# Patch-token encoder with multi-head attention between two mixture-of-experts layers

A Trainium2 kernel in raw Bass, and a series of changes to it. Each change is traced through the code, then its result is given.

The kernel normalises and projects image patches, applies a gated mixture of experts, then 32 attention heads (`NH`), then a second mixture, and stores the tokens three times. In attention the PE writes scores for row maxima into banks 0 and 1 some steps ahead (`LEAD`), and `vector` reduces them, counting in `max_done`. The negated maxima are transposed through bank 0 (`max_turn`), copied to `mT`, and sent by `sync` through DRAM into rows 96 and 97 of `Qs`, so that `score_tile` gives scores with the maximum already subtracted. `scalar` takes the exponent and copies the context to `CT`, the PE projects it, `vector` divides and `pool` sums the heads of a group. Every handover between engines is a counted semaphore; head slots of `Qs`, `Ks`, `XVs` and `VBs` are reused every four heads.

## The inputs

The reference program's inputs, by name, type and shape:

~~~text
x: float32 [4, 3, 224, 224]
L0_tok_ln1_g: float32 [192]
L0_tok_ln1_b: float32 [192]
L0_tok_W1: float32 [192, 64]
L0_tok_b1: float32 [64]
L0_tok_ln2_g: float32 [64]
L0_tok_ln2_b: float32 [64]
L0_tok_Wp1: float32 [64, 64]
L0_tok_bp1: float32 [64]
L0_tok_lnp_g: float32 [64]
L0_tok_lnp_b: float32 [64]
L0_tok_Wp2: float32 [64, 64]
L0_tok_bp2: float32 [64]
L0_attn_wq: float32 [64, 64]
L0_attn_wk: float32 [64, 64]
L0_attn_wv: float32 [64, 64]
L0_attn_wa: float32 [64, 128]
L0_attn_wg: float32 [64, 64]
L0_attn_wo: float32 [64, 64]
L0_attn_gn_weight: float32 [64]
L0_attn_gn_bias: float32 [64]
L0_attn_bias: float32 [64]
L0_ffn_sW1: float32 [64, 64]
L0_ffn_sb1: float32 [64]
L0_ffn_sW2: float32 [64, 128]
L0_ffn_sb2: float32 [128]
L0_ffn_sW3: float32 [128, 64]
L0_ffn_sb3: float32 [64]
L0_ffn_eW1: float32 [4, 64, 128]
L0_ffn_eb1: float32 [4, 128]
L0_ffn_eW2: float32 [4, 128, 64]
L0_ffn_eb2: float32 [4, 64]
L0_ffn_eW3: float32 [4, 64, 64]
L0_ffn_eb3: float32 [4, 64]
L0_ffn_gW: float32 [64, 4]
L0_ffn_gb: float32 [4]
L1_attn_Q: float32 [8, 32, 64]
L1_attn_K: float32 [8, 32, 64]
L1_attn_VO: float32 [8, 64, 64]
L1_ffn_router_w: float32 [8, 64]
L1_ffn_w1: float32 [8, 64, 64]
L1_ffn_b1: float32 [8, 64]
L1_ffn_w2: float32 [8, 64, 64]
L1_ffn_b2: float32 [8, 64]
~~~

## The kernel

This version passes the check below. Parts that the changes do not touch are left out, as marked.

~~~python
from contextlib import ExitStack
import numpy as np
import concourse.bass as bass
from concourse import mybir
from concourse.alu_op_type import AluOpType as ALU
F32 = mybir.dt.float32
F32R = mybir.dt.float32r
ACT = mybir.ActivationFunctionType
AX = mybir.AxisListType
B, C, IMG, PS = 4, 3, 224, 8
NP = IMG // PS
TOK = NP * NP
HALF = TOK // 2
HCOL = NP // 2
D = 64
FEAT = C * PS * PS
KF = FEAT // 2
REP = 3
EPS = 1e-5
T = 112
NT = TOK // T
HEADS, R = 8, 32
HG = 4
NH = B * HEADS
TURN = 0
LEAD = 15
E0, E1 = 4, 8
GT = 98
NGT = HALF // GT
HROWS = 98
GROUPS = 7
class Tally:
    def __init__(self, start=0):
        self.n, self.reg = start, 0
    def one(self):
        self.n += 1
        return 1
    def now(self):
        return self.reg + self.n
    def next(self):
        return self.reg + self.n + 1
def repeat(engine, start, stop, per, body):
    before = {t: t.n for t in per}
    with engine.Fori(start, stop) as i:
        for t, k in per.items():
            t.reg = (i - start) * k if start else i * k
        body(i)
        for t, k in per.items():
            assert t.n - before[t] == k, (t.n - before[t], k)
    for t, k in per.items():
        t.n, t.reg = before[t] + k * (stop - start), 0
TABLE_A = [("ident", 128), ("center", 128), ("mean", 128), ("w1", 2 * D), ("wp1", 128), ("wp2", 128),
           ("wg", 128), ("wo", 128), ("sw1", 128), ("ew1", E0 * 2 * 128), ("ew2", E0 * D),
           ("ew3", E0 * 128), ("sw2", 2 * 128), ("sw3", D), ("gw", 2 * E0), ("eb3", 128),
           ("sel0", E0 * 128), ("gb", 2 * E0), ("idx0", E0),
           ("qk", 2 * 2 * 2 * 128), ("vo", HEADS * D), ("fold", D), ("e63", 1),
           ("ln1_g", 2), ("ln1_b", 2), ("b1", 1), ("ln2_g", 1), ("ln2_b", 1), ("bp1", 1),
           ("lnp_g", 1), ("lnp_b", 1), ("bp2", 1), ("gn_w", 1), ("gn_b", 1), ("abias", 1),
           ("sb1", 1), ("eb1", E0), ("sb2", 1), ("eb2", E0), ("sb3", 1)]
TABLE_B = [("ident", 128), ("center", 128), ("mean", 128), ("router", 2 * E1), ("mw1", E1 * 128),
           ("mw2", E1 * 128), ("mb2", 128), ("sel1", E1 * 128), ("idx1", E1), ("mb1", E1)]
def columns(table):
    at, out = 0, {}
    for name, n in table:
        out[name] = (at, at + n)
        at += n
    return out, at
COLS_A, WIDTH_A = columns(TABLE_A)
COLS_B, WIDTH_B = columns(TABLE_B)
def build(nc, x, table_a, table_b, out):
    ctx = ExitStack()
    with ctx:
        def sem(name):
            return ctx.enter_context(nc.semaphore(name))
        def sb(stack, name, shape, dt=F32):
            return stack.enter_context(nc.sbuf_tensor(name, shape, dt))
        wb = sb(ctx, "wb", [128, WIDTH_B])
        H = sb(ctx, "H", [128, B, HALF])
        xhat = sb(ctx, "xhat", [128, B, HALF])
        eps = sb(ctx, "eps", [128, 1])
        VB = sb(ctx, "VB", [128, HEADS, 2 * D + 2])
        XV = sb(ctx, "XV", [T, B, NT, D])
        reg1 = ExitStack()
        X = sb(reg1, "X", [T, C, PS, IMG])
# ... lines 85 to 103 left out
        QKH = sb(reg1, "QKH", [128, 2, B * 2, TOK], F32R)
        QKL = sb(reg1, "QKL", [128, 2, B * 2, TOK], F32R)
# ... lines 106 to 109 left out
        XF = sb(reg2, "XF", [D, B, TOK])
# ... lines 111 to 116 left out
        PT = sb(reg2, "PT", [T, 2, TOK])
        CT = sb(reg2, "CT", [128, 4 * T])
# ... lines 119 to 124 left out
        OUT = sb(reg2, "OUT", [T, 2 * B, NT * D])
# ... lines 126 to 134 left out
        OT = sb(reg1, "OT", [T, 2, 4, 128])
        reg1.close()
        row_store = [nc.dram_tensor(f"row_store{n}", (2, TOK), F32, kind="Internal").ap() for n in range(4)]
        P = ctx.enter_context(nc.psum_tensor("P", [128, 8, 512], F32))
        def bank(n, w=HALF):
            return P[:, n, 0:w]
        def A(name, rows=128):
            lo, hi = COLS_A[name]
            return wa[0:rows, lo:hi]
        def Bt(name, rows=128):
            lo, hi = COLS_B[name]
            return wb[0:rows, lo:hi]
        def col(name, n=0, rows=128):
            lo = COLS_A[name][0] + n
            return wa[0:rows, lo:lo + 1]
        def square_buf(S):
            return sqm if S == 5 else sq
        def rstd_buf(S):
            return rsm if S == 5 else rs
        TOK2, POOL3, GATE, MOE0, ATT, MOE1 = range(6)
        pixels_in, wa_in, wb_in = sem("pixels_in"), sem("wa_in"), sem("wb_in")
# ... lines 156 to 173 left out
        rows_out = sem("rows_out")
        max_full, max_done, mhl_ready = sem("max_full"), sem("max_done"), sem("mhl_ready")
        turn_full, turn_done = sem("turn_full"), sem("turn_done")
        st_full, exp_done, av_done, ctx_done = sem("st_full"), sem("exp_done"), sem("av_done"), sem("ctx_done")
        proj_full, proj_done = sem("proj_full"), sem("proj_done")
        sums, join_full = sem("sums"), sem("join_full")
        out_full, out_copied, stored = sem("out_full"), sem("out_copied"), [sem(f"stored{b}") for b in range(B)]
        block = ctx.enter_context(nc.Block())
        H_AFTER = {GATE: 0, MOE0: B, ATT: 2 * B, MOE1: 3 * B}
# ... lines 183 to 198 left out
                            n += 1
                    index["s1", b] = n
                    n += 1
            base = n
            for b in range(B + 1):
                if b >= 1:
                    index["wT1", b - 1] = n
                    n += 1
                if b < B:
                    for e in range(E1):
                        index["g1", b, e] = n
                        n += 1
            return index, base
        HID, HID1 = hid_index()
        @block.sync
        def _(sync):
            for b in range(B):
                sync.dma_start(X[NP * b:NP * (b + 1), :, :, :].rearrange("i c p w -> i c (p w)"),
                               x[b].rearrange("c (i p) w -> i c (p w)", p=PS)).then_inc(pixels_in, 16)
            sync.dma_start(wb[:, :], table_b).then_inc(wb_in, 16)
            for b in range(B):
                sync.wait_ge(normed, 4 * ATT + b + 1)
                for h in range(2):
                    sync.dma_start(XF[:, b, h * HALF:(h + 1) * HALF],
                                   xhat[h * D:(h + 1) * D, b, :]).then_inc(xf_in[b], 16)
            sync.wait_ge(slots_set, 1)
            def fill(i, b, group, s):
                rows = slice(s * R, (s + 1) * R)
                for dst, src in ((Qs[0:R, s, :], QKH[rows, 0, i, :]), (Qs[R:2 * R, s, :], QKH[rows, 0, i, :]),
                                 (Qs[2 * R:3 * R, s, :], QKL[rows, 0, i, :]),
                                 (Ks[0:R, s, :], QKH[rows, 1, i, :]), (Ks[R:2 * R, s, :], QKL[rows, 1, i, :]),
                                 (Ks[2 * R:3 * R, s, :], QKH[rows, 1, i, :])):
                    sync.dma_start(dst.bitcast(F32), src.bitcast(F32)).then_inc(slot_in[s], 16)
                sync.dma_start(XVs[:, s, :], XV[:, b, :, :].rearrange("p t d -> p (t d)")).then_inc(slot_in[s], 16)
                sync.dma_start(VBs[:, s, :], VB[:, group * 4 + s, :]).then_inc(slot_in[s], 16)
            def max_rows(i, s):
                sync.wait_ge(turn_done, 4 * i + s + 1)
                n = 4 * i + s
                sync.dma_start(row_store[s].rearrange("r (t c) -> (r t) c", c=T), mT[:, :].bitcast(F32)).then_inc(rows_out, 16)
                sync.wait_ge(rows_out, 16 * n + 16)
                sync.dma_start(Qs[96:98, s, :].bitcast(F32), row_store[s]).then_inc(mrow_in[s], 16)
            for s in range(4):
                fill(0, 0, 0, s)
            max_rows(0, 0)
            max_rows(0, 1)
            def heads(i, b, group):
                for s in range(4):
                    max_rows(i + (s >= 2), (s + 2) % 4)
                    sync.wait_ge(proj_full, 4 * i + s + 1)
                    fill(i + 1, b, group, s)
            def image(b):
                heads(2 * b, b, 1)
                heads(2 * b + 1, b + 1, 0)
            repeat(sync, 0, B - 1, {}, image)
            heads(2 * B - 2, B - 1, 1)
            for s in range(2, 4):
                max_rows(2 * B - 1, s)
            rows = out.rearrange("b (k i j) d -> b k i j d", k=REP, i=NP)
            for b in range(B):
                sync.wait_ge(out_copied, 2 * (b + 1))
                for k in range(REP):
                    for h in range(2):
                        for jj in range(4):
                            nct = 4 if jj < 2 else 3
                            dst = rows[b, k, :, :, :][:, h * HCOL + jj:h * HCOL + min(jj + 4 * (nct - 1) + 1, HCOL):4, :]
                            sync.dma_start(dst, OT[jj * NP:(jj + 1) * NP, b % 2, 0:nct, h * D:(h + 1) * D]).then_inc(stored[b], 16)
            for b in range(B):
                sync.wait_ge(stored[b], 16 * REP * 8)
        @block.scalar
        def _(scalar):
            scalar.dma_start(wa[:, :], table_a).then_inc(wa_in, 16)
            steps = Tally()
            def deviations(g, p):
                scalar.wait_ge(stats_ready, g + 1)
                nc.scalar.activation(sd[:, p, :], mv[:, p, :, 1], ACT.Sqrt, bias=eps[0:T, :]).then_inc(sd_ready, 1)
            def turned_patches(g, p):
                scalar.wait_ge(turned, g + 1)
                for k in range(2):
                    nc.scalar.activation(xT[:, p, k, :], P[0:KF, 2 * p + k, 0:4 * T], ACT.Identity,
                                         bias=col("ln1_b", k, KF), scale=col("ln1_g", k, KF)).then_inc(xT_ready, 1)
            def tokens_out(g, p):
                scalar.wait_ge(patch_full, g + 1)
                nc.scalar.activation(
                    state.rearrange("p b (j i) -> p b j i", i=NP)[:, :, bass.ds(2 * g, 2), :].rearrange("p b j i -> p j b i"),
                    P[:, 4 + p, 0:2 * T].rearrange("p (j b i) -> p j b i", j=2, b=B), ACT.Identity,
                    bias=col("b1")).then_inc(t0_done, 1)
            scalar.wait_ge(eps_set, 1)
            scalar.wait_ge(wa_in, 16)
            deviations(0, 0)
            deviations(1, 1)
            turned_patches(0, 0)
            def cycle(g, p):
                deviations(g + 1, 1 - p)
                turned_patches(g, p)
                tokens_out(g - 1, 1 - p)
            def two(i):
                cycle(2 * i + 1, 1)
                cycle(2 * i + 2, 0)
            repeat(scalar, 0, 2, {}, two)
            cycle(5, 1)
# ... lines 299 to 301 left out
            def norm(S):
                for b in range(B):
                    scalar.wait_ge(centred, 4 * S + b + 1)
                    nc.scalar.activation(square_buf(S)[:, b, :], bank(b), ACT.Square).then_inc(squared, 1)
                for b in range(B):
                    scalar.wait_ge(var_full, 4 * S + b + 1)
                    nc.scalar.activation(rstd_buf(S)[:, b, :], bank(4 + b), ACT.Ln, bias=eps[:, :]).then_inc(act_step, steps.one())
                for b in range(B):
                    scalar.wait_ge(act_step, steps.now() - (B - 1 - b))
                    nc.scalar.activation(rstd_buf(S)[:, b, :], rstd_buf(S)[:, b, :], ACT.Exp, scale=-0.5).then_inc(rstd_ready, 1)
# ... lines 312 to 328 left out
            def exponents(gate, n):
                src, dst = (gate.dif, gate.ex) if n == 0 else (gate.d21, gate.e21)
                nc.scalar.activation(dst, src, ACT.Exp).then_inc(expo_out, 1)
            def hidden(key, dst, func, bias=None, rows=128, width=HALF):
                k = HID[key]
                scalar.wait_ge(hid_full, k + 1)
                nc.scalar.activation(dst, P[0:rows, k % 4, 0:width], func, **({} if bias is None else dict(bias=bias)))\
                  .then_inc(hid_done, 1)
            for b in range(B + 1):
# ... lines 338 to 349 left out
                if b < B:
                    for e in range(E0):
                        for h in range(2):
                            hidden(("l1", b, e, h), h1[:, e, h, :], ACT.Relu, col("eb1", e))
                            if b == 0 and e == 0 and h == 0:
                                scalar.wait_ge(expo_in, 1)
                                exponents(gate0, 0)
# ... lines 357 to 368 left out
            def exp_tile(k, p, first):
                scalar.wait_ge(st_full, k + 1)
                if not first:
                    scalar.wait_ge(av_done, k - 1)
                nc.scalar.activation(PT[:, p, :].rearrange("p (c n) -> p c n", c=2), P[0:T, 2 + 2 * p:4 + 2 * p, 0:HALF],
                                     ACT.Exp, scale=float(D) ** -0.5).then_inc(exp_done, 1)
            def context_out(n, first):
                scalar.wait_ge(av_done, 7 * n + 7)
                if not first:
                    scalar.wait_ge(proj_full, n)
                nc.scalar.activation(CT[:, :], P[:, 6, 0:4 * T], ACT.Copy).then_inc(ctx_done, 1)
            def four_heads(i, first=False):
                for s in range(4):
                    for u in range(NT):
                        n, step = 4 * i + s, 7 * s + u
                        exp_tile(7 * n + u, step % 2, first and step < 2)
                        if u == 0 and not (first and s == 0):
                            context_out(n - 1, first and s == 1)
            four_heads(0, True)
            repeat(scalar, 1, 8, {}, four_heads)
            context_out(NH - 1, False)
            norm(MOE1)
            scalar.wait_ge(expo_in, 3)
# ... lines 392 to 408 left out
        def _(pool):
            def heads(i, first=False):
                for s in range(1, 4):
                    pool.wait_ge(proj_done, 4 * i + s + 1)
                    if not (first and s == 1):
                        pool.wait_ge(sums, 3 * i + s - 1)
                    nc.gpsimd.tensor_tensor(OUT[:, i, :], OUT[:, i, :], part[:, s % 2, :], ALU.add).then_inc(sums, 1)
            heads(0, True)
            repeat(pool, 1, 2 * B, {}, heads)
        @block.tensor
        def _(pe):
            def mm(dst, lhsT, rhs, start=True, stop=True, **more):
                return nc.tensor.matmul(dst, lhsT, rhs, start=start, stop=stop, **more)
            pe.wait_ge(wa_in, 16)
            for h in range(2):
                last = mm(P[h * D:(h + 1) * D, 7, 0:HEADS * D], A("fold", D), A("vo", D))
            last.then_inc(vo_full, 1)
            def turn(g, p):
                pe.wait_ge(xn_ready, g + 1)
                for q in range(4):
                    for k in range(2):
                        last = nc.tensor.transpose(P[0:KF, 2 * p + k, q * T:(q + 1) * T], xn[:, p, q, k * KF:(k + 1) * KF],
                                                   A("ident", T)[:, 0:T])
                last.then_inc(turned, 1)
            def project(g, p):
                pe.wait_ge(xT_ready, 2 * g + 2)
                w1 = A("w1", KF).rearrange("p (k d) -> p k d", k=2)
                for k in range(2):
                    for h in range(2):
                        last = mm(P[h * D:(h + 1) * D, 4 + p, 0:2 * T], w1[:, k, :], xT[:, p, k, 2 * T * h:2 * T * (h + 1)],
                                  k == 0, k == 1)
                last.then_inc(patch_full, 1)
            turn(0, 0)
            def two(i):
                turn(2 * i + 1, 1)
                project(2 * i, 0)
                turn(2 * i + 2, 0)
                project(2 * i + 1, 1)
            repeat(pe, 0, 3, {}, two)
            project(6, 0)
            def norm(S, src, source, count):
                for b in range(B):
                    pe.wait_ge(source, count(b))
                    mm(bank(b), Bt("center"), src[:, b, :]).then_inc(centred, 1)
                for b in range(B):
                    pe.wait_ge(squared, 4 * S + b + 1)
                    mm(bank(4 + b), Bt("mean"), square_buf(S)[:, b, :]).then_inc(var_full, 1)
# ... lines 456 to 474 left out
            def logits(weights, E, S):
                pe.wait_ge(normed, 4 * S + B)
                for b in range(B):
                    for ct in range(NGT):
                        at = (b * NGT + ct) * 2 * E
                        last = mm(P[0:GT, 4, at:at + 2 * E], xhat[:, b, ct * GT:(ct + 1) * GT], weights)
                last.then_inc(logits_full, 1)
            def bank_of(key, first):
                k = HID[key]
                if k - 4 >= first:
                    pe.wait_ge(hid_done, k - 3)
                return k % 4
            def gate_rows(key, wsp, b, first):
                n = bank_of(key, first)
                for ct in range(NGT):
                    last = nc.tensor.transpose(P[0:96, n, ct * GT:(ct + 1) * GT], wsp[:, b * NGT + ct, :].bitcast(F32),
                                               Bt("ident", GT)[:, 0:GT])
                last.then_inc(hid_full, 1)
# ... lines 493 to 496 left out
            def first_layer(b):
                for e in range(E0):
                    for h in range(2):
                        mm(bank(bank_of(("l1", b, e, h), 0)), ew1[:, e, h, :], xhat[:, b, :]).then_inc(hid_full, 1)
                mm(bank(bank_of(("s1", b), 0)), A("sw1"), xhat[:, b, :]).then_inc(hid_full, 1)
            def broadcast_gate(sel, rows, n):
                if n >= 2:
                    pe.wait_ge(wbc_done, n - 1)
                mm(bank(5 + n % 2), sel, rows).then_inc(wbc_full, 1)
# ... lines 506 to 533 left out
                    if e + 2 < E0:
                        broadcast_gate(sel0r[:, e + 2, :], wT0[:, :], E0 * b + e + 2)
                    pe.wait_ge(wbc_done, E0 * b + e + 1)
                    last = mm(bank(7), ew3[:, e, :], h2[:, e, :], False, e == E0 - 1, skip_group_check=True)
                last.then_inc(moe_full, 1)
            norm(ATT, H, h_ready, lambda b: B + b + 1)
            qk = A("qk").rearrange("p (q g h n) -> p q g h n", q=2, g=2, h=2)
            for b in range(B):
                pe.wait_ge(normed, 4 * ATT + b + 1)
                for k in range(8):
                    if 8 * b + k >= 4:
                        pe.wait_ge(qk_lo, 8 * b + k - 3)
                    elif b == 0:
                        pe.wait_ge(normed, 4 * ATT + B)
                    mm(bank(k % 4), qk[:, k // 4, k // 2 % 2, k % 2, :], xhat[:, b, :]).then_inc(qk_full, 1)
                pe.wait_ge(xf_in[b], 32)
                for t in range(NT):
                    last = nc.tensor.transpose(P[0:T, 4 + b, t * D:(t + 1) * D], XF[:, b, t * T:(t + 1) * T],
                                               A("ident", D)[:, 0:D])
                last.then_inc(xv_full, 1)
            pe.wait_ge(xv_done, B)
            pe.wait_ge(qk_lo, 8 * B)
            def max_tile(i, s, t, c, first=False):
                if t == 0 and c == 0:
                    pe.wait_ge(slot_in[s], 128 * (i + 1))
                if not first:
                    pe.wait_ge(max_done, 14 * (4 * i + s) + 2 * t + c - 1)
                mm(P[0:T, c, 0:HALF], Qs[0:96, s, t * T:(t + 1) * T], Ks[0:96, s, c * HALF:(c + 1) * HALF]).then_inc(max_full, 1)
            def max_turn(i, s):
                pe.wait_ge(mhl_ready, 4 * i + s + 1)
                nc.tensor.transpose(P[0:2 * NT, 0, 0:T], mhl[:, :].bitcast(F32), Bt("ident", T)[:, 0:T]).then_inc(turn_full, 1)
            def score_tile(i, s, u, p, first):
                k = 7 * (4 * i + s) + u
                if u == 0:
                    pe.wait_ge(mrow_in[s], 16 * (i + 1))
                if not first:
                    pe.wait_ge(exp_done, k - 1)
                for c in range(2):
                    last = mm(P[0:T, 2 + 2 * p + c, 0:HALF], Ks[:, s, u * T:(u + 1) * T], Qs[:, s, c * HALF:(c + 1) * HALF])
                last.then_inc(st_full, 1)
            def context_tile(i, s, u, p, first):
                n = 4 * i + s
                if u == 0:
                    if not first:
                        pe.wait_ge(ctx_done, n)
                pe.wait_ge(exp_done, 7 * n + u + 1)
                tiles = PT[:, p, :].rearrange("p (t c) -> p t c", c=T)
                xv = XVs[:, s, u * D:(u + 1) * D]
                mm(P[0:D, 6, 0:4 * T], xv, tiles[:, 0:7:2, :], u == 0, u == NT - 1)
                mm(P[D:128, 6, 0:3 * T], xv, tiles[:, 1:6:2, :], u == 0, u == NT - 1).then_inc(av_done, 1)
            def head_out(i, s, first):
                n = 4 * i + s
                pe.wait_ge(ctx_done, n + 1)
                if not first:
                    pe.wait_ge(proj_done, n)
                for k in range(4):
                    w = 2 * D + 2 if k < 3 else D + 1
                    last = mm(P[0:T, 7, k * 130:k * 130 + w], CT[:, k * T:(k + 1) * T], VBs[:, s, 0:w])
                last.then_inc(proj_full, 1)
            def four_heads(i, first=False, final=False):
                for s in range(4):
                    for u in range(NT):
                        step = 7 * s + u
                        ahead = step + LEAD
                        more = not (final and ahead >= 28)
                        tile = (i + ahead // 28, ahead // 7 % 4, ahead % 7)
                        score_tile(i, s, u, step % 2, first and step < 2)
                        if u == TURN and not (final and s == 3):
                            pe.wait_ge(max_done, 14 * (4 * i + s) + 2 * (TURN + LEAD) - 1 if more else 14 * NH - 1)
                            max_turn(i + (s == 3), (s + 1) % 4)
                            pe.wait_ge(turn_done, 4 * i + s + 2)
                        if more:
                            max_tile(*tile, 0)
                        if not (first and step == 0):
                            before = step - 1
                            context_tile(i if before >= 0 else i - 1, before // 7 % 4, before % 7, before % 2,
                                         first and before < 7)
                        if u == 2 and not (first and s == 0):
                            head_out(i if s else i - 1, (s - 1) % 4, first and s == 1)
                        if more:
                            max_tile(*tile, 1)
            for j in range(LEAD):
                if j == 8:
                    pe.wait_ge(max_done, 2 * j - 1)
                    max_turn(0, 0)
                    pe.wait_ge(turn_done, 1)
                for c in range(2):
                    max_tile(0, j // 7, j % 7, c, j == 0)
            four_heads(0, first=True)
            repeat(pe, 1, 7, {}, four_heads)
            four_heads(7, final=True)
            context_tile(7, 3, 6, 1, False)
            head_out(7, 3, False)
            pe.wait_ge(sums, 3 * 2 * B)
            ident = Bt("ident", T)
            for b in range(B):
                for t in range(NT):
                    lo, hi = t * T, (t + 1) * T
                    pieces = []
                    if lo < HALF:
                        pieces.append((0, lo, min(hi, HALF), 0))
                    if hi > HALF:
                        pieces.append((1, max(lo, HALF) - HALF, hi - HALF, max(lo, HALF) - lo))
                    for h, c0, c1, skip in pieces:
                        for group in range(2):
                            last = mm(P[h * D:(h + 1) * D, b, c0:c1], OUT[:, 2 * b + group, t * D:(t + 1) * D],
                                      ident[:, skip:skip + c1 - c0], group == 0, group == 1)
                last.then_inc(join_full, 1)
            norm(MOE1, H, h_ready, lambda b: 2 * B + b + 1)
            logits(Bt("router"), E1, MOE1)
            mw1 = Bt("mw1").rearrange("p (e n) -> p e n", e=E1)
            mw2 = Bt("mw2").rearrange("p (e n) -> p e n", e=E1)
            def hidden_layer(b):
                for e in range(E1):
                    mm(bank(bank_of(("g1", b, e), HID1)), mw1[:, e, :], xhat[:, b, :]).then_inc(hid_full, 1)
            hidden_layer(0)
            for b in range(B):
                if b == 0:
                    pe.wait_ge(gates_ready, 2)
                    pe.wait_ge(sel1_ready, 1)
                gate_rows(("wT1", b), gate1.wsp, b, HID1)
                if b + 1 < B:
                    hidden_layer(b + 1)
                pe.wait_ge(hid_done, HID["wT1", b] + 1)
                rows = wT1[:, b % 2, :]
                at = B * E0 + E1 * b
                for e in range(2):
                    broadcast_gate(sel1r[:, e, :], rows, at + e)
# ... lines 662 to 670 left out
            for b in range(B):
# ... lines 672 to 676 left out
                for ct in range(4):
                    w = T if ct < 3 else HALF - 3 * T
                    last = nc.tensor.transpose(P[0:w, 4 + b % 2, ct * 128:(ct + 1) * 128], H[:, b, ct * T:ct * T + w],
                                               Bt("ident"))
                last.then_inc(out_full, 1)
        @block.vector
        def _(vector):
            steps = Tally()
            def own():
                vector.wait_ge(vec_step, steps.now())
# ... lines 687 to 689 left out
            def pixels(g, q):
                return X.rearrange("p c r w -> p (c r) w")[:, :, bass.ds((q // 2 * HCOL + 2 * g + q % 2) * PS, PS)]
            def stats(g, p):
                for q in range(4):
                    nc.vector.bn_stats(bst[:, p, q, :], pixels(g, q)).then_inc(vec_step, steps.one())
            def moments(g, p):
                for q in range(4):
                    last = nc.vector.bn_aggr(mv[:, p, q, :], bst[:, p, q, :])
                last.then_inc(stats_ready, 1)
            def apply(g, p):
                vector.wait_ge(sd_ready, g + 1)
                nc.vector.reciprocal(ri[:, p, :], sd[:, p, :]).then_inc(vec_step, steps.one())
                own()
                for q in range(4):
                    last = nc.vector.tensor_scalar(xn[:, p, q, :].rearrange("p (r w) -> p r w", w=PS), pixels(g, q),
                                                   mv[:, p, q, 0:1], ri[:, p, q:q + 1], ALU.subtract, ALU.mult)
                last.then_inc(xn_ready, 1)
# ... lines 707 to 713 left out
            def cycle(g, p):
                stats(g + 1, 1 - p)
                apply(g, p)
                moments(g + 1, 1 - p)
            def two(i):
                cycle(2 * i + 1, 1)
                cycle(2 * i + 2, 0)
# ... lines 721 to 734 left out
            def norm(S):
                for b in range(B):
                    vector.wait_ge(rstd_ready, 4 * S + b + 1)
                    ins = nc.vector.tensor_tensor(xhat[:, b, :], bank(b), rstd_buf(S)[:, b, :], ALU.mult)
                    if S == TOK2:
                        ins.then_inc(vec_step, steps.one())
                        own()
                        ins = nc.vector.tensor_scalar(xhat[:, b, :], xhat[:, b, :], col("ln2_g"), col("ln2_b"), ALU.mult, ALU.add)
                    ins.then_inc(normed, 1)
# ... lines 744 to 751 left out
            def tt(o, a, b_, op):
                nc.vector.tensor_tensor(o, a, b_, op).then_inc(vec_step, steps.one())
                own()
            def reduce(o, a, op):
                nc.vector.tensor_reduce(o, a, AX.X, op).then_inc(vec_step, steps.one())
                own()
            def gating(gate, E, bias, idx, pair_softmax, asked):
                N = B * NGT * 2
                wide = [GT, N, E]
                def over(r):
                    return r.unsqueeze(2).broadcast_to(wide)
                vector.wait_ge(logits_full, asked["logits"])
                lg = P[0:GT, 4, 0:N * E].rearrange("p (n e) -> p n e", e=E)
                if bias is not None:
                    tt(gate.a[:, :, :], lg, bias.unsqueeze(1).broadcast_to(wide), ALU.add)
                    lg = gate.a[:, :, :]
# ... lines 768 to 788 left out
                if pair_softmax:
# ... lines 790 to 795 left out
                    tt(gate.v2[:, :], gate.e21, gate.v1[:, :], ALU.mult)
                else:
                    tt(gate.m[:, :], gate.v1[:, :], gate.v2[:, :], ALU.add)
                    nc.vector.tensor_scalar(gate.m[:, :], gate.m[:, :], 1e-12, None, ALU.max).then_inc(vec_step, steps.one())
# ... lines 800 to 814 left out
            gating(gate0, E0, A("gb", GT)[:, 0:E0], A("idx0", GT), True, {"logits": 1, "exp": 1})
            def times_gate(n, buf):
                vector.wait_ge(wbc_full, n + 1)
                nc.vector.tensor_tensor(buf, bank(5 + n % 2), buf, ALU.mult).then_inc(wbc_done, 1)
            for b in range(B):
                for e in range(E0):
                    times_gate(E0 * b + e, h2[:, e, :])
                vector.wait_ge(moe_full, b + 1)
                nc.vector.scalar_tensor_tensor(H[:, b, :], bank(7), col("sb3"), H[:, b, :], ALU.add, ALU.add)\
                  .then_inc(h_ready, 1)
            norm(ATT)
            for n in range(8 * B):
                b, k = n // 8, n % 8
                cols = (slice(None), k // 4, 2 * b + k // 2 % 2, slice(k % 2 * HALF, (k % 2 + 1) * HALF))
                vector.wait_ge(qk_hi, n + 1)
                nc.vector.tensor_tensor(QKL[cols], bank(k % 4), QKH[cols].bitcast(F32), ALU.subtract).then_inc(qk_lo, 1)
            vector.wait_ge(xv_done, B)
            nc.vector.memset(P[D:128, 6, 3 * T:4 * T], 0.0)
            nc.vector.memset(Ks[96:98, :, :].bitcast(F32), 1.0).then_inc(slots_set, 1)
            def row_max(i, s, t, c):
                vector.wait_ge(max_full, 14 * (4 * i + s) + 2 * t + c + 1)
                nc.vector.tensor_reduce(mx[:, c, t:t + 1], bank(c)[0:T, :], AX.X, ALU.max).then_inc(max_done, 1)
            def minus_max(i, s):
                vector.wait_ge(max_done, 14 * (4 * i + s) + 14)
                nc.vector.tensor_tensor(mxf[:, :], mx[:, 0, :], mx[:, 1, :], ALU.max).then_inc(vec_step, steps.one())
                own()
                nc.vector.tensor_scalar(mhl[:, 0:NT], mxf[:, :], -1.0, None, ALU.mult).then_inc(vec_step, steps.one())
                own()
                nc.vector.scalar_tensor_tensor(mhl[:, NT:2 * NT], mxf[:, :], -1.0, mhl[:, 0:NT].bitcast(F32),
                                               ALU.mult, ALU.subtract).then_inc(mhl_ready, 1)
            def max_rows(i, s):
                vector.wait_ge(turn_full, 4 * i + s + 1)
                nc.vector.tensor_copy(mT[:, :], P[0:2 * NT, 0, 0:T]).then_inc(turn_done, 1)
            def divide(i, s):
                n = 4 * i + s
                vector.wait_ge(proj_full, n + 1)
                got = P[0:T, 7, 0:NT * (D + 1)].rearrange("p (t d) -> p t d", d=D + 1)
                nc.vector.reciprocal(zi[:, :], got[:, :, D]).then_inc(vec_step, steps.one())
                own()
                over = zi[:, :].unsqueeze(2).broadcast_to([T, NT, D])
                dst = OUT[:, i, :] if s == 0 else part[:, s % 2, :]
                if s == 3:
                    vector.wait_ge(sums, 3 * i + 1)
                elif s and not (isinstance(i, int) and i == 0):
                    vector.wait_ge(sums, 3 * i - (s == 2))
                nc.vector.tensor_tensor(dst.rearrange("p (t d) -> p t d", d=D), got[:, :, 0:D], over, ALU.mult)\
                  .then_inc(proj_done, 1)
            def four_heads(i, first=False, final=False):
                for s in range(4):
                    for u in range(NT):
                        ahead = 7 * s + u + LEAD
                        more = not (final and ahead >= 28)
                        tile = (i + ahead // 28, ahead // 7 % 4, ahead % 7)
                        if u == TURN and not (final and s == 3):
                            max_rows(i + (s == 3), (s + 1) % 4)
                        if more:
                            row_max(*tile, 0)
                        if u == 3 and not (first and s == 0):
                            divide(i if s else i - 1, (s - 1) % 4)
                        if more:
                            row_max(*tile, 1)
                            if ahead % 7 == 6:
                                minus_max(i + ahead // 28, ahead // 7 % 4)
            for j in range(LEAD):
                if j in (7, 14):
                    minus_max(0, j // 7 - 1)
                if j == 8:
                    max_rows(0, 0)
                for c in range(2):
                    row_max(0, j // 7, j % 7, c)
            four_heads(0, first=True)
            repeat(vector, 1, 7, {steps: 4 * 3}, four_heads)
            four_heads(7, final=True)
            divide(7, 3)
            for b in range(B):
                vector.wait_ge(join_full, b + 1)
                nc.vector.tensor_tensor(H[:, b, :], bank(b), H[:, b, :], ALU.add).then_inc(h_ready, 1)
            nc.vector.tensor_copy(sel1r[:, :, :], Bt("sel1", 96).rearrange("p (e n) -> p e n", e=E1)).then_inc(sel1_ready, 1)
            nc.vector.memset(gate1.wsp[:, :, :].bitcast(F32), 0.0).then_inc(vec_step, steps.one())
            own()
            norm(MOE1)
            gating(gate1, E1, None, Bt("idx1", GT), False, {"logits": 2, "exp": 3})
            for b in range(B):
                for e in range(E1):
                    times_gate(B * E0 + E1 * b + e, g1[:, b % 2, e, :])
                vector.wait_ge(moe_full, B + b + 1)
                tt(xhat[:, b, :], bank(7), xhat[:, b, :], ALU.add)
                nc.vector.tensor_tensor(H[:, b, :], xhat[:, b, :], H[:, b, :], ALU.add).then_inc(h_ready, 1)
class Gate:
    def __init__(self, tile, E):
        N = B * NGT * 2
        wide = {n: tile(f"gate{E}_{n}", [GT, N, E]) for n in ("a", "dif", "ex", "p", "s1", "s2")}
        flat = {n: tile(f"gate{E}_{n}", [GT, N]) for n in ("m", "v1", "v2", "d21", "e21")}
        self.a, self.p, self.s1, self.s2 = wide["a"], wide["p"], wide["s1"], wide["s2"]
        self.dif, self.ex = wide["dif"][:, :, :], wide["ex"][:, :, :]
        self.m, self.v1, self.v2 = flat["m"], flat["v1"], flat["v2"]
        self.d21, self.e21 = flat["d21"][:, :], flat["e21"][:, :]
        self.wsp = tile(f"gate{E}_wsp", [GT, B * NGT, 96], F32R)
def kernel(**inputs):
    import concourse.bacc as bacc
    from concourse.bass_utils import run_bass_kernel_spmd as run
    a = {k: np.asarray(v) for k, v in inputs.items()}
    tok = {k[7:]: v for k, v in a.items() if k.startswith("L0_tok_")}
    gate = {k[8:]: v for k, v in a.items() if k.startswith("L0_attn_")}
    moe0 = {k[7:]: v for k, v in a.items() if k.startswith("L0_ffn_")}
    moe1 = {k[7:]: v for k, v in a.items() if k.startswith("L1_ffn_")}
    def table(cols, width, blocks):
        t = np.zeros((128, width), np.float32)
        for name, value in blocks.items():
            lo, hi = cols[name]
            t[0:value.shape[0], lo:hi] = value.reshape(value.shape[0], hi - lo)
        return t
    def diag(w):
        m = np.zeros((128, 2 * w.shape[1]), np.float32)
        m[0:D, 0:w.shape[1]] = w
        m[D:128, w.shape[1]:] = w
        return m
    def side(w):
        m = np.zeros((128, 2, w.shape[1]), np.float32)
        m[0:D, 0] = w
        m[D:128, 1] = w
        return m
    def twice(v):
        return np.concatenate([v, v]).reshape(128, 1)
    def features(v):
        v = v.reshape(PS * PS, C, -1).transpose(1, 0, 2).reshape(2, KF, -1)
        return v.transpose(1, 0, 2)
    def selectors(E):
        m = np.zeros((96, E, 128), np.float32)
        for e in range(E):
            for h in range(2):
                m[h * E + e, e, h * D:(h + 1) * D] = 1
                m[32 + h * E + e, e, h * D:(h + 1) * D] = 1
        return m
    def gate_biases(v):
        E = v.shape[0]
        m = np.zeros((96, 128), np.float32)
        for h in range(2):
            for r in (0, 32):
                m[r + h * E:r + (h + 1) * E, h * D:(h + 1) * D] = v
        return m
# ... lines 956 to 965 left out
    table_a = table(COLS_A, WIDTH_A, common | {
# ... lines 967 to 971 left out
        "sel0": selectors(E0), "gb": np.tile(moe0["gb"], (128, 2)),
        "idx0": np.tile(np.arange(E0, 0, -1, dtype=np.float32), (128, 1)),
# ... lines 974 to 980 left out
    table_b = table(COLS_B, WIDTH_B, common | {
        "router": diag(moe1["router_w"].T), "mw1": np.stack([diag(moe1["w1"][e]) for e in range(E1)], 1),
        "mw2": np.stack([diag(moe1["w2"][e]) for e in range(E1)], 1), "mb2": gate_biases(moe1["b2"]),
        "sel1": selectors(E1), "idx1": np.tile(np.arange(E1, 0, -1, dtype=np.float32), (128, 1)),
# ... lines 985 to 987 left out
    aps = [nc.dram_tensor(n, v.shape, F32, kind="ExternalInput").ap() for n, v in arrays.items()]
    result = nc.dram_tensor("out", (B, REP * TOK, D), F32, kind="ExternalOutput").ap()
# ... lines 990 to 993 left out
~~~

## The check

Each version is built for the chip and then run in the instruction-level simulator with its race detector on. The run must end, and the outputs must be finite and agree with the reference within bounds. A version can fail by a data race (a PSUM bank conflict among them), a semaphore race, a deadlock, NaN or inf, wrong values, a read of memory that it has not written, or a refusal by the build. The simulator fills memory that was never written with NaN and refuses most reads of bytes that still belong to an earlier tile.

## Change 1, to the kernel above

~~~diff
--- before.py
+++ after.py
@@ -613,8 +613,8 @@
                         if more:
                             max_tile(*tile, 1)
             for j in range(LEAD):
-                if j == 8:
-                    pe.wait_ge(max_done, 2 * j - 1)
+                if j == 9:
+                    pe.wait_ge(max_done, 2 * 9 - 1)
                     max_turn(0, 0)
                     pe.wait_ge(turn_done, 1)
                 for c in range(2):
~~~

The change moves the PE's first `max_turn(0, 0)`, with its waits, from `j == 8` to `j == 9` of the lead-in loop and raises the `max_done` wait from 15 to 17. Two things are to be checked: whether `vector` reaches 17 on `max_done` before its own `max_rows(0, 0)` waits on `turn_full`, and whether bank 0's scores are reduced before the transpose overwrites them.

On `vector` the lead-in loop still runs `max_rows(0, 0)` at `j == 8`, after the `row_max` pairs of j = 0 to 7. `max_done` therefore stands at 16 when `vector.wait_ge(turn_full, 4 * i + s + 1)` asks for 1. The 17th increment belongs to the first `row_max` of `j == 8`, which follows `max_rows` in a strict FIFO queue (the Trainium skill, "PSUM — Partial Sum Buffer").

The PE issues both tiles of `j == 8`, whose own waits are 15 and 16, and then stops at `pe.wait_ge(max_done, 2 * 9 - 1)`. `turn_full` rises only through `max_turn`, and its first call, `max_turn(0, 0)`, lies behind that wait. The PE needs reduction 17, `vector` needs the transpose first, and neither moves. `sync` then waits for `turn_done` 1 and `scalar` for `st_full` 1 without end.

Tile 2j + c uses bank c, so before `j == 9` bank 0's last tile is number 16, and its reduction is the 17th. The count 17 does protect bank 0, but it cannot be reached: a deadlock.

Verdict: it deadlocks.

Result: the version deadlocked.

~~~text
DeadlockException: Deadlock detected!
simulate(): machine quiescent with 20 timeline(s) still parked — deadlock:
  core 0 I-1025: parked on SemWait { wait: SyncWait { sync_type: semaphore, id: 161, ant_name: Some("st_full"), wait_mode: sem_ge_imm, wait_value: Some(1), wait_reg: None }, receive_overhead_ns: 8 }
  core 0 I-1027: parked on DeviceAcquire { device: Engine { engine: Activation, component: WAIT_STAGE }, role: OTHER, parts: DeviceParts { mask: 65535, mode: 0 } }
  core 0 I-1029: parked on DeviceAcquire { device: Engine { engine: Activation, component: WAIT_STAGE }, role: OTHER, parts: DeviceParts { mask: 65535, mode: 0 } }
  core 0 I-103: parked on SemWait { wait: SyncWait { sync_type: semaphore, id: 160, ant_name: Some("turn_done"), wait_mode: sem_ge_imm, wait_value: Some(1), wait_reg: None }, receive_overhead_ns: 0 }
[cut]
~~~

## Change 2, to the kernel above

~~~diff
--- before.py
+++ after.py
@@ -22,8 +22,8 @@
 HEADS, R = 8, 32
 HG = 4
 NH = B * HEADS
-TURN = 0
-LEAD = 15
+TURN = 3
+LEAD = 12
 E0, E1 = 4, 8
 GT = 98
 NGT = HALF // GT
@@ -240,10 +240,9 @@
             for s in range(4):
                 fill(0, 0, 0, s)
             max_rows(0, 0)
-            max_rows(0, 1)
             def heads(i, b, group):
                 for s in range(4):
-                    max_rows(i + (s >= 2), (s + 2) % 4)
+                    max_rows(i + (s == 3), (s + 1) % 4)
                     sync.wait_ge(proj_full, 4 * i + s + 1)
                     fill(i + 1, b, group, s)
             def image(b):
@@ -251,7 +250,7 @@
                 heads(2 * b + 1, b + 1, 0)
             repeat(sync, 0, B - 1, {}, image)
             heads(2 * B - 2, B - 1, 1)
-            for s in range(2, 4):
+            for s in range(1, 4):
                 max_rows(2 * B - 1, s)
             rows = out.rearrange("b (k i j) d -> b k i j d", k=REP, i=NP)
             for b in range(B):
@@ -599,7 +598,7 @@
                         tile = (i + ahead // 28, ahead // 7 % 4, ahead % 7)
                         score_tile(i, s, u, step % 2, first and step < 2)
                         if u == TURN and not (final and s == 3):
-                            pe.wait_ge(max_done, 14 * (4 * i + s) + 2 * (TURN + LEAD) - 1 if more else 14 * NH - 1)
+                            pe.wait_ge(max_done, 14 * (4 * i + s + 1) + 14 + 2 * (not (final and s == 2)) - 1)
                             max_turn(i + (s == 3), (s + 1) % 4)
                             pe.wait_ge(turn_done, 4 * i + s + 2)
                         if more:
@@ -613,8 +612,8 @@
                         if more:
                             max_tile(*tile, 1)
             for j in range(LEAD):
-                if j == 8:
-                    pe.wait_ge(max_done, 2 * j - 1)
+                if j == 9:
+                    pe.wait_ge(max_done, 2 * 9 - 1)
                     max_turn(0, 0)
                     pe.wait_ge(turn_done, 1)
                 for c in range(2):
@@ -873,12 +872,12 @@
                             divide(i if s else i - 1, (s - 1) % 4)
                         if more:
                             row_max(*tile, 1)
-                            if ahead % 7 == 6:
+                            if u == 1:
                                 minus_max(i + ahead // 28, ahead // 7 % 4)
             for j in range(LEAD):
-                if j in (7, 14):
-                    minus_max(0, j // 7 - 1)
-                if j == 8:
+                if j == 7:
+                    minus_max(0, 0)
+                if j == 9:
                     max_rows(0, 0)
                 for c in range(2):
                     row_max(0, j // 7, j % 7, c)
~~~

The change sets `TURN` to 3 and `LEAD` to 12, and refits the lead-in, the `minus_max` step, the `max_done` wait and the order of `sync`'s `max_rows`. Two things are to be checked: whether `max_done` reaches the awaited count before `vector` waits in `max_rows`, with bank 0 reduced, and whether each head's `mT` is stored before `score_tile` needs `mrow_in` and before `mT` is rewritten.

In the lead-in `vector` reaches `max_rows(0, 0)` at `j == 9` after 18 reductions; the PE asks for 17, which covers tile 16, bank 0's last. Write n for `4 * i + s`. At `u == 3` `vector` has reduced steps 0 to 7n + 14, so 14n + 30 increments exist before its `turn_full` wait. The PE asks for 14n + 29, the reduction of tile 14n + 28, bank 0's last. With `final and s == 2` it asks for 447 of 448, and tile 446 is bank 0's last. `minus_max` for head n + 1 ran at `u == 1`.

`max_rows` for head n + 1 on `sync` needs `turn_done` n + 2, raised at `u == 3` of head n. The `fill` before it needs `proj_full` n, raised by `head_out` at `u == 2` of head n. Both precede the `mrow_in` wait at `u == 0` of head n + 1. `slot_in` for head n + 4 is awaited at step 7n + 16, after the `head_out` at step 7n + 9 that its `fill` follows. The PE issues that head's `max_turn` only after passing head n's `mrow_in` wait, and `sync` awaited `rows_out` before that store, so `mT` is read before `vector` rewrites it.

Verdict: it passes the check.

Result: the version passed the check.

## Change 3, on top of change 2

~~~diff
--- before.py
+++ after.py
@@ -598,7 +598,7 @@
                         tile = (i + ahead // 28, ahead // 7 % 4, ahead % 7)
                         score_tile(i, s, u, step % 2, first and step < 2)
                         if u == TURN and not (final and s == 3):
-                            pe.wait_ge(max_done, 14 * (4 * i + s + 1) + 14 + 2 * (not (final and s == 2)) - 1)
+                            pe.wait_ge(max_done, 14 * (4 * i + s + 1) + 14 + 4 * (not (final and s == 2)) - 1)
                             max_turn(i + (s == 3), (s + 1) % 4)
                             pe.wait_ge(turn_done, 4 * i + s + 2)
                         if more:
~~~

The change raises the `max_done` count that the PE awaits before `max_turn` by two, except in the `final and s == 2` case. Two things are to be checked: whether the last value of `max_done` in the `final and s == 2` case covers bank 0, and whether in all other cases `vector` makes that many `row_max` increments before its `max_rows` waits on `turn_full`.

Write n for `4 * i + s`. With `final and s == 2`, n is 30 and the new factor is multiplied by zero, so the count is 14 * 31 + 14 - 1 = 447. `vector` makes 448 reductions in all, the last at `s == 2`, `u == 1`, where `ahead` is 27. Its `max_rows` comes at `u == 3`. Tile 446 is bank 0's last and its reduction is the 447th, so this case holds.

Everywhere else the count is 14n + 31. At n = 0, `u == 3`, the PE asks for 31. The lead-in gave 12 steps and `u` of 0 to 2 gave three more: 30 tiles and 30 reductions. `vector` then waits in `max_rows` for `turn_full` 2, which stands at 1 from the lead-in.

Increment 31 is the `row_max(*tile, 0)` that `vector` runs after that `max_rows`, and its tile is the `max_tile(*tile, 0)` that the PE issues after its own wait. `turn_full` 2 comes from the `max_turn` behind the same wait. Each engine holds what the other needs; `scalar` uses four score tiles and waits for the fifth: a deadlock.

Verdict: it deadlocks.

Result: the version deadlocked.

~~~text
DeadlockException: Deadlock detected!
simulate(): machine quiescent with 18 timeline(s) still parked — deadlock:
  core 0 I-1033: parked on SemWait { wait: SyncWait { sync_type: semaphore, id: 161, ant_name: Some("st_full"), wait_mode: sem_ge_imm, wait_value: Some(5), wait_reg: None }, receive_overhead_ns: 4 }
  core 0 I-118: parked on SemWait { wait: SyncWait { sync_type: semaphore, id: 160, ant_name: Some("turn_done"), wait_mode: sem_ge_reg, wait_value: None, wait_reg: Some("SP_tmp_115") }, receive_overhead_ns: 0 }
  core 0 I-1421: parked on SemWait { wait: SyncWait { sync_type: semaphore, id: 166, ant_name: Some("proj_done"), wait_mode: sem_ge_imm, wait_value: Some(2), wait_reg: None }, receive_overhead_ns: 35 }
[cut]
~~~

## Change 4, on top of change 2

~~~diff
--- before.py
+++ after.py
@@ -855,7 +855,7 @@
                 if s == 3:
                     vector.wait_ge(sums, 3 * i + 1)
                 elif s and not (isinstance(i, int) and i == 0):
-                    vector.wait_ge(sums, 3 * i - (s == 2))
+                    vector.wait_ge(sums, 3 * i + (s == 2) - (s == 1))
                 nc.vector.tensor_tensor(dst.rearrange("p (t d) -> p t d", d=D), got[:, :, 0:D], over, ALU.mult)\
                   .then_inc(proj_done, 1)
             def four_heads(i, first=False, final=False):
~~~

The change alters the `sums` count that `divide` awaits, from `3 * i - 1` to `3 * i + 1` at `s == 2` and from `3 * i` to `3 * i - 1` at `s == 1`. Two things are to be checked: whether `pool` can reach the `s == 2` count before that `divide` finishes, and whether `pool` has finished reading `part[:, 1, :]` when `divide` rewrites it at `s == 1`.

The `pool` add for (i, s) is increment 3i + s of `sums`. At `s == 2` `divide` now awaits 3i + 1, the add of (i, 1). That add needs `proj_done` 4i + 2, raised by `divide` of (i, 1), which `vector` runs one head earlier, and `sums` 3i. Nothing in it needs `divide` of (i, 2), so the count is reached. The last reader of `part[:, 0, :]` was the add of (i - 1, 2), increment 3i - 1, which is covered too.

At `s == 1` `divide` writes `part[:, 1, :]`. Its last reader is the add of (i - 1, 3), since 3 % 2 is 1, and that is increment 3i. The wait now asks for 3i - 1. At i = 1 it asks for 2, the same count that lets the third add begin, so that add may still be reading.

No other wait helps. `proj_full` 6 leads back through `head_out` to `proj_done` 5, raised by a `divide` with `s == 0` that awaits no `sums`. Engines synchronise only through semaphores (the Trainium skill, "Trainium Architecture — The Big Picture"), so write and read of `part` race.

Verdict: it fails with a data race.

Result: the version failed with a data race.

~~~text
RaceCondition: Single-core race (core 0)
WRITE(part) without proper synchronization with prior op READ(part) which is Pool instruction #8, but this WRITE is only synchronized with Pool instructions through #7.
Prior Instruction I-1427 :  PL TensorTensor wait:S[sums]>=2 out=[dt.float32@OUT_set:[[3584, 112], [1, 448]]] in=[dt.float32@OUT_set:[[3584, 112], [1, 448]], dt.float32@part_set+448:[[896, 112], [1, 448]]] op=AluOpType.add  update:S[sums]++1
Current Instruction I-4475 : DVE TensorTensor wait:S[sums]>=R[DVE_tmp_4472] out=[dt.float32@part_set+448:[[896, 112], [1, 448]]] in=[dt.float32@P_set+3584:[[4096, 112], [65, 7], [1, 64]], dt.float32@zi_set:[[7, 112], [1, 7], [0, 64]]] op=AluOpType.mult  update:S[proj_done]++1
~~~
